# A change to a kernel

A Trainium2 kernel in Tile. Each change is traced through the code before it is run; then its result is given, and at the end why.

## The reference

~~~python
import numpy as np
import jax
import jax.numpy as jnp
def _softmax(x, axis=-1):
    return jax.nn.softmax(x, axis=axis)
def _gelu(x):
    return jax.nn.gelu(x, approximate=True)
def _silu(x):
    return jax.nn.silu(x)
def _sigmoid(x):
    return jax.nn.sigmoid(x)
def _layernorm(x, axis=-1, eps=1e-05):
    m = jnp.mean(x, axis=axis, keepdims=True)
    v = jnp.var(x, axis=axis, keepdims=True)
    return (x - m) / jnp.sqrt(v + eps)
def _scatter_add(tgt, idx, src, axis=0):
    return tgt.at[idx].add(src)
def _segment_sum(src, seg, n):
    return jax.ops.segment_sum(src, seg, n)
kernel_name = 'mk_sandwich_d1_jaxref_r8_67650f'
def setup_inputs(seed: int=0):
    np.random.seed(seed)
    _w = jnp.asarray
    def _L0_attn_setup():
        import jax, jax.numpy as jnp
        import numpy as np
        B, T, C = (4, 512, 256)
        key = jax.random.key(seed)
        k0, k1, k2, k3 = jax.random.split(key, 4)
        s = 0.02
        x = jax.random.normal(k0, (B, T, C), jnp.float32)
        W_act = jax.random.normal(k1, (C, 2 * C), jnp.float32) * s
        W_val = jax.random.normal(k2, (C, C), jnp.float32) * s
        W_rec = jax.random.normal(k3, (C, 2 * C), jnp.float32) * s
        return {'x': x, 'W_act': W_act, 'W_val': W_val, 'W_rec': W_rec}
    _L0_attn_in = _L0_attn_setup()
    def _L0_ffn_setup():
        import jax, jax.numpy as jnp
        import numpy as np
        B, S, H = (2, 64, 256)
        E, I, K = (64, 176, 6)
        NS = 2
        SH_I = I * NS
        key = jax.random.key(seed)
        ks = jax.random.split(key, 6)
        s = 0.02
        return {'hidden_states': jax.random.normal(ks[0], (B, S, H), jnp.float32), 'gate_w': jax.random.normal(ks[1], (E, H), jnp.float32) * s, 'experts_w1': jax.random.normal(ks[2], (E, I, H), jnp.float32) * s, 'experts_w2': jax.random.normal(ks[3], (E, H, I), jnp.float32) * s, 'shared_gate_up': jax.random.normal(ks[4], (2 * SH_I, H), jnp.float32) * s, 'shared_down': jax.random.normal(ks[5], (H, SH_I), jnp.float32) * s}
    _L0_ffn_in = _L0_ffn_setup()
    _d = {'L0_attn_x': _L0_attn_in['x'], 'L0_attn_W_act': _L0_attn_in['W_act'], 'L0_attn_W_val': _L0_attn_in['W_val'], 'L0_attn_W_rec': _L0_attn_in['W_rec'], 'L0_ffn_gate_w': _L0_ffn_in['gate_w'], 'L0_ffn_experts_w1': _L0_ffn_in['experts_w1'], 'L0_ffn_experts_w2': _L0_ffn_in['experts_w2'], 'L0_ffn_shared_gate_up': _L0_ffn_in['shared_gate_up'], 'L0_ffn_shared_down': _L0_ffn_in['shared_down']}
    _x0 = _d['L0_attn_x']
    _d['L0_attn_x'] = jax.random.normal(jax.random.fold_in(jax.random.key(seed), 1), (2, 512, 256), dtype=_x0.dtype)
    del _x0
    return _d
def reference(L0_attn_x, L0_attn_W_act, L0_attn_W_val, L0_attn_W_rec, L0_ffn_gate_w, L0_ffn_experts_w1, L0_ffn_experts_w2, L0_ffn_shared_gate_up, L0_ffn_shared_down):
    def _L0_attn_ref(x, W_act, W_val, W_rec):
        import jax, jax.numpy as jnp
        import numpy as np
        B, T, C = (4, 512, 256)
        Bx, Tx, Cx = x.shape
        shifted = jnp.concatenate([jnp.zeros_like(x[:, :1]), x[:, :-1]], axis=1)
        ct = jnp.concatenate([shifted, x], axis=-1)
        xv = jax.nn.sigmoid(jax.nn.relu(jnp.einsum('btk,ck->btc', ct, W_act)))
        z = xv.reshape(Bx, Tx, Cx // 2, 2)
        re, im = (z[..., 0], z[..., 1])
        mag = jnp.sqrt(re * re + im * im)
        m = jax.lax.cummax(mag, axis=1)
        re, im = (re / m, im / m)
        def cmul(a, b):
            ar, ai = a
            br, bi = b
            return (ar * br - ai * bi, ar * bi + ai * br)
        re_p, im_p = jax.lax.associative_scan(cmul, (re, im), axis=1)
        kv = jnp.stack([re_p, im_p], axis=-1).reshape(Bx, Tx, Cx)
        r = jax.nn.sigmoid(jax.nn.relu(jnp.einsum('btk,ck->btc', ct, W_rec)))
        return jnp.einsum('btk,ck->btc', kv, W_val) * r ** 4
    def _L0_ffn_ref(hidden_states, gate_w, experts_w1, experts_w2, shared_gate_up, shared_down):
        import jax, jax.numpy as jnp
        import numpy as np
        B, S, H = (2, 64, 256)
        E, I, K = (64, 176, 6)
        NS = 2
        SH_I = I * NS
        orig_shape = hidden_states.shape
        x = hidden_states.reshape(-1, orig_shape[-1])
        router_logits = x @ gate_w.T
        probs = jax.nn.softmax(router_logits, axis=-1)
        topk_w, topk_idx = jax.lax.top_k(probs, K)
        topk_w = topk_w / jnp.sum(topk_w, axis=-1, keepdims=True)
        combine = jnp.sum(jax.nn.one_hot(topk_idx, E, dtype=x.dtype) * topk_w[..., None], axis=1)
        h = jax.nn.silu(jnp.einsum('th,eih->tei', x, experts_w1))
        y = jnp.einsum('tei,ehi->teh', h, experts_w2)
        routed_out = jnp.einsum('teh,te->th', y, combine)
        gu = x @ shared_gate_up.T
        g, u = jnp.split(gu, 2, axis=-1)
        shared_out = jax.nn.silu(g) * u @ shared_down.T
        return (routed_out + shared_out).reshape(orig_shape)
    x = L0_attn_x
    x = x + _layernorm(_L0_attn_ref(_layernorm(x, axis=-1), L0_attn_W_act, L0_attn_W_val, L0_attn_W_rec), axis=-1)
    x = x + _layernorm(_L0_ffn_ref(_layernorm(x, axis=-1), L0_ffn_gate_w, L0_ffn_experts_w1, L0_ffn_experts_w2, L0_ffn_shared_gate_up, L0_ffn_shared_down), axis=-1)
    return x
_drawn_inputs = setup_inputs
def setup_inputs(seed=0):
    import zlib
    import numpy as np
    out = dict(_drawn_inputs(seed))
    spreads = {}
    factors = {}
    for name, (base, spread) in spreads.items():
        noise = np.random.default_rng([zlib.crc32(name.encode()), seed]).standard_normal(out[name].shape)
        drawn = base * np.exp(spread * noise) if base else spread * noise
        out[name] = jnp.asarray(drawn.astype(out[name].dtype))
    for name, factor in factors.items():
        out[name] = (out[name] * factor).astype(out[name].dtype)
    return out
~~~

## The kernel

This version passes the check below. Parts that the changes do not touch are left out, as marked.

~~~python
from contextlib import ExitStack
import concourse.bass as bass
import concourse.tile as tile
from concourse import mybir
from concourse.bass import ts
from concourse.masks import make_identity
from concourse._compat import with_exitstack
F32 = mybir.dt.float32
BF16 = mybir.dt.bfloat16
I32 = mybir.dt.int32
U32 = mybir.dt.uint32
AF = mybir.ActivationFunctionType
ALU = mybir.AluOpType
AX = mybir.AxisListType
P = 128
B, T, C = 2, 512, 256
NT = B * T
NTT = NT // P
TPB = T // P
KC = C // P
E, I, TOPK = 64, 176, 6
IB = I - P
SH = 352
EPS = 1e-5
SH_CHUNKS = [(0, 128), (128, 128), (256, 96)]
CAP = NT
NOV = NT * TOPK // P
FLOAT = 1
G = 2
NG = E // G
DEST = C + E
ROW = DEST + E
WROW = 2 * I + C
SEL = 131072.0
MAGIC = 12582912.0
NEG = -3.0e38
GONE = -3.3e38
FAR = 1048576.0
ORDERED = {mybir.EngineType.PE, mybir.EngineType.DVE, mybir.EngineType.Activation, mybir.EngineType.SP}
SYNC = mybir.DependencyInfo(mybir.DependencyClass.Sync, mybir.DependencyReason.DATA)
@with_exitstack
def block_kernel(ctx: ExitStack, tc, x, w_act, w_rec, w_val, gate, wa, wb, wb_one, sh_gu, sh_dn, out):
    nc = tc.nc
    const = ctx.enter_context(tc.tile_pool(name="const", bufs=1))
    data = ctx.enter_context(tc.tile_pool(name="data", bufs=1))
    stat = ctx.enter_context(tc.tile_pool(name="stat", bufs=4))
    FIRST, SECOND = 9, 3
    wpool = ctx.enter_context(tc.tile_pool(name="wpool", bufs=FIRST))
    dram = ctx.enter_context(tc.tile_pool(name="dram", bufs=1, space=bass.MemoryType.DRAM))
    ps = ctx.enter_context(tc.tile_pool(name="ps", bufs=7, space=bass.MemoryType.PSUM))
    mix_stack = ExitStack()
    work = mix_stack.enter_context(tc.tile_pool(name="work", bufs=2))
    mix = mix_stack.enter_context(tc.tile_pool(name="mix", bufs=1))
    x_sb = data.tile([P, NTT, C], F32, name="x_sb")
# ... lines 55 to 59 left out
    w_act_sb = mix.tile([P, 4, C], F32, name="w_act_sb")
    nc.sync.dma_start(w_act_sb, w_act.rearrange("(k p) c -> p k c", p=P))
    w_rec_sb = mix.tile([P, 4, C], F32, name="w_rec_sb")
    nc.sync.dma_start(w_rec_sb, w_rec.rearrange("(k p) c -> p k c", p=P))
    w_val_sb = mix.tile([P, 2, C], F32, name="w_val_sb")
    nc.sync.dma_start(w_val_sb, w_val.rearrange("r p c -> p r c"))
    gate_sb = const.tile([P, KC, E], F32, name="gate_sb")
    nc.sync.dma_start(gate_sb, gate.rearrange("(k p) e -> p k e", p=P))
    sh_gu_sb = const.tile([P, KC, 2 * SH], F32, name="sh_gu_sb")
    nc.sync.dma_start(sh_gu_sb, sh_gu.rearrange("(k p) j -> p k j", p=P))
    sh_dn_sb = const.tile([P, len(SH_CHUNKS), C], F32, name="sh_dn_sb")
# ... lines 71 to 73 left out
    def load_weights(g, pool):
        wa_sb = pool.tile([P, G, WROW], F32, tag="wa", name="wa_sb")
        nc.sync.dma_start(wa_sb, wa[g * G : (g + 1) * G].rearrange("g p r -> p g r"))
        wb_sb = pool.tile([G * IB, G, C], F32, tag="wb", name="wb_sb")
        nc.sync.dma_start(wb_sb, wb[g])
        weights[g] = (wa_sb, wb_sb)
    ident = const.tile([P, P], F32, name="ident")
    make_identity(nc, ident)
    eps_sb = const.tile([P, 1], F32, name="eps_sb")
    nc.gpsimd.memset(eps_sb, EPS)
    upper = const.tile([P, P], BF16, name="upper")
# ... lines 85 to 89 left out
    ones = const.tile([P, P], BF16, name="ones")
    nc.gpsimd.memset(ones, 1.0)
    big = const.tile([P, P], BF16, name="big")
# ... lines 93 to 97 left out
    iota_i = const.tile([P, P], I32, name="iota_i")
    nc.gpsimd.iota(iota_i, pattern=[[1, P]], base=0, channel_multiplier=0)
    iota_f = const.tile([P, P], F32, name="iota_f")
    nc.gpsimd.tensor_copy(iota_f, iota_i)
    part_i = const.tile([P, 1], I32, name="part_i")
    nc.gpsimd.iota(part_i, pattern=[[0, 1]], base=0, channel_multiplier=1)
    part_f = const.tile([P, 1], F32, name="part_f")
    nc.gpsimd.tensor_copy(part_f, part_i)
    where = const.tile([P, NTT, 2], BF16, name="where")
    nc.gpsimd.tensor_scalar(where[:, :, 0], iota_f[:, :NTT], 1.0, None, ALU.add)
    nc.gpsimd.tensor_copy(where[:, :, 1], part_f.to_broadcast([P, NTT]))
    ecap = const.tile([P, E], BF16, name="ecap")
    nc.gpsimd.memset(ecap, 0.0)
    nc.gpsimd.tensor_scalar(ecap[0:1, :], iota_f[0:1, :E], float(CAP), None, ALU.mult)
    blank = const.tile([P, ROW], F32, name="blank")
    nc.gpsimd.memset(blank[:, :DEST], 0.0)
    nc.gpsimd.iota(blank[:, DEST:].bitcast(I32), pattern=[[0, E]], base=int(FAR), channel_multiplier=0)
    xs_d = dram.tile([E * CAP, ROW], F32, name="xs_d")
    xs_v = xs_d.rearrange("(e r) c -> r e c", e=E)
    for e in range(0, E, 16):
        nc.sync.dma_start(xs_v[:P, e : e + 16, :], blank.unsqueeze(1).to_broadcast([P, 16, ROW]))
    tok_d = dram.tile([NT, ROW], F32, name="tok_d")
    tok_v = tok_d.rearrange("(i p) c -> p i c", p=P)
    for g in range(FIRST):
        load_weights(g, wpool)
    tok = data.tile([P, NTT, ROW], F32, name="tok")
    first_i = const.tile([P, NTT], I32, name="first_i")
# ... lines 125 to 131 left out
    first_f = const.tile([P, NTT], F32, name="first_f")
    nc.gpsimd.tensor_copy(first_f, first_i)
    y_d = dram.tile([NT * TOPK, C], F32, name="y_d")
    y_sh = data.tile([P, NTT, C], F32, name="y_sh")
    order = ExitStack()
    order.enter_context(tc.manual_schedule(engines=ORDERED))
    def inverse_root(var, n, tag):
        r = stat.tile([P, n], F32, tag=tag, name=tag)
        nc.scalar.activation(r, var, AF.Ln, bias=eps_sb)
        nc.scalar.activation(r, r, AF.Exp, scale=-0.5)
        return r
    def logs():
        nc.scalar.preload_act_table_set("natural_log_exp_and_others")
    def measured(src, mv):
        st = stat.tile([P, 6], F32, tag="st", name="st")
        nc.vector.bn_stats(st, src)
        nc.vector.bn_aggr(mv, st)
    xnT = mix.tile([P, KC, B, T + 1], F32, name="xnT")
    nc.gpsimd.memset(xnT[:, :, :, 0:1], 0.0)
    z = mix.tile([P, 2, B, T], F32, name="z")
    r4 = mix.tile([P, NTT, C], F32, name="r4")
    def first_norm(b):
        xn = work.tile([P, TPB, C], F32, tag="xn", name="xn", bufs=2)
        for i in range(0, TPB, 2):
            mv = stat.tile([P, 2, 2], F32, tag="mv", name="mv")
            for j in range(2):
                measured(x_sb[:, b * TPB + i + j, :], mv[:, j, :])
            rstd = inverse_root(mv[:, :, 1], 2, "rstd2")
            for j in range(2):
                nc.vector.tensor_scalar(
                    xn[:, i + j, :], x_sb[:, b * TPB + i + j, :], mv[:, j, 0:1], rstd[:, j : j + 1],
                    ALU.subtract, ALU.mult,
                )
        return xn
    H = T // 2
    def to_channels(b, u, xn):
        pt = ps.tile([P, KC, H], F32, tag="ps", name="pt")
        for k in range(KC):
            for i in range(H // P):
                nc.tensor.transpose(pt[:, k, ts(i, P)], xn[:, u * (H // P) + i, ts(k, P)], ident)
        nc.scalar.copy(xnT[:, :, b, 1 + u * H : 1 + (u + 1) * H], pt)
    sq = mix.tile([P, 2, NT], F32, name="sq")
    mm, t1 = sq[:, 0, :], sq[:, 1, :]
    cm = mix.tile([P, NT], F32, name="cm")
    rm = mix.tile([P, NT], F32, name="rm")
    def project_z(b, u):
        pz = ps.tile([P, 2, H], F32, tag="ps", name="pz")
        for ri in range(2):
            for kk in range(4):
                o = u * H + kk // KC
                nc.tensor.matmul(
                    pz[:, ri, :],
                    w_act_sb[:, kk, ts(ri, P)],
                    xnT[:, kk % KC, b, o : o + H],
                    start=(kk == 0),
                    stop=(kk == 3),
                )
        zu = z[:, :, b, ts(u, H)]
        nc.scalar.activation(zu, pz, AF.Sigmoid)
        nc.scalar.activation(sq[:, :, b * T + u * H : b * T + (u + 1) * H], zu, AF.Square)
    def project_r(b):
        for i in range(b * TPB, (b + 1) * TPB, 2):
            pr = ps.tile([P, 2, C], F32, tag="ps", name="pr")
            for j in range(2):
                t0 = ((i + j) % TPB) * P
                for kk in range(4):
                    o = t0 + kk // KC
                    nc.tensor.matmul(
                        pr[:, j, :],
                        xnT[:, kk % KC, b, o : o + P],
                        w_rec_sb[:, kk, :],
                        start=(kk == 0),
                        stop=(kk == 3),
                    )
            rr = r4[:, i : i + 2, :]
            nc.scalar.activation(rr, pr, AF.Sigmoid)
            nc.scalar.activation(rr, rr, AF.Square)
            nc.scalar.activation(rr, rr, AF.Square)
    def largest(b, u, n):
        lo = b * T + u * n
        s = slice(lo, lo + n)
        nc.vector.tensor_scalar(t1[:, s], t1[:, s], 0.25, None, ALU.max)
        nc.vector.scalar_tensor_tensor(mm[:, s], mm[:, s], 0.25, t1[:, s], ALU.max, ALU.add)
        yield
        nc.vector.tensor_tensor_scan(
            cm[:, s], mm[:, s], mm[:, s], cm[:, lo - 1 : lo] if u else 0.0, ALU.max, ALU.max
        )
        nc.scalar.activation(t1[:, s], cm[:, s], AF.Ln)
        nc.scalar.activation(rm[:, s], t1[:, s], AF.Exp, scale=-0.5)
        nc.scalar.activation(t1[:, s], rm[:, s], AF.Square)
        yield
    def divide(b, u, n):
        s = slice(b * T + u * n, b * T + (u + 1) * n)
        nc.vector.scalar_tensor_tensor(mm[:, s], t1[:, s], -0.5, cm[:, s], ALU.mult, ALU.mult)
        nc.vector.scalar_tensor_tensor(rm[:, s], mm[:, s], 1.5, rm[:, s], ALU.add, ALU.mult)
        yield
        zu = z[:, :, b, ts(u, n)]
        nc.vector.scalar_tensor_tensor(
            zu, zu, 0.5, rm[:, s].unsqueeze(1).to_broadcast([P, 2, n]), ALU.max, ALU.mult
        )
        yield
    def times(dst, low):
        shape = list(dst.shape)
        m = mix.tile([P, 2 * T], F32, tag="m", name="m", bufs=2)
        size = 1
        for d in shape[2:]:
            size *= d
        halves = []
        for u in range(2):
            h = m[:, u * T : u * T + 2 * size]
            if len(shape) == 3:
                h = h.rearrange("p (r n) -> p r n", r=2)
            else:
                h = h.rearrange("p (r n h) -> p r n h", r=2, n=shape[2])
            nc.vector.tensor_mul(h, dst, low[:, u : u + 1].to_broadcast(shape))
            halves.append(h)
        yield
        nc.vector.tensor_sub(dst[:, 0], halves[0][:, 0], halves[1][:, 1])
        nc.vector.tensor_add(dst[:, 1], halves[0][:, 1], halves[1][:, 0])
        yield
    LEVELS = 3
    def ups(b, u, n):
        for k in range(LEVELS):
            h = 1 << k
            v = z[:, :, b, ts(u, n)].rearrange("p r (n w) -> p r n w", w=2 * h)
            yield from times(v[:, :, :, 2 * h - 1], v[:, :, :, h - 1])
    def across(b):
        ends = z[:, :, b, :].rearrange("p r (n w) -> p r n w", w=1 << LEVELS)[:, :, :, (1 << LEVELS) - 1]
        for k in range(T.bit_length() - 1 - LEVELS):
            h = 1 << k
            v = ends.rearrange("p r (n w h) -> p r n w h", w=2, h=h)
            yield from times(v[:, :, :, 1, :], v[:, :, :, 0, h - 1 : h])
    def downs(b):
        for k in reversed(range(LEVELS)):
            h = 1 << k
            v = z[:, :, b, :].rearrange("p r (n w) -> p r n w", w=2 * h)
            yield from times(v[:, :, 1:, h - 1], v[:, :, :-1, 2 * h - 1])
    def chain(*parts):
        for part in parts:
            yield from part
    x2T = data.tile([P, KC, NT], F32, name="x2T")
    hsh = data.tile([P, len(SH_CHUNKS), NT], F32, name="hsh")
    sel = data.tile([P, NTT, E], BF16, name="sel")
    lg = data.tile([P, NTT, E + 10], F32, name="lg")
    nc.gpsimd.memset(lg[:, :, E : E + 2], NEG)
    none_sel = const.tile([P, E], BF16, name="none_sel")
    nc.gpsimd.memset(none_sel, 0.0)
    rank = data.tile([P, NTT, E], F32, name="rank")
    slot_i = data.tile([P, NTT, TOPK], I32, name="slot_i")
    shift = data.tile([P, NTT], F32, name="shift")
    cnt = ps.tile([P, E], F32, tag="cnt", name="cnt", bufs=1)
    scatters = []
    def values(b):
        pvs = []
        for i in range(0, TPB, 2):
            pv = ps.tile([P, 2, C], F32, tag="ps", name="pv")
            for j in range(2):
                for ri in range(2):
                    nc.tensor.matmul(
                        pv[:, j, :], z[:, ri, b, ts(i + j, P)], w_val_sb[:, ri, :],
                        start=(ri == 0), stop=(ri == 1),
                    )
                pvs.append(pv[:, j, :])
        return pvs
    def token_tile(t, pv):
        xt = x_sb[:, t, :]
        y = work.tile([P, C], F32, tag="y", name="y", bufs=4)
        nc.vector.scalar_tensor_tensor(y, r4[:, t, :], 0.0625, pv, ALU.max, ALU.mult)
        mv = stat.tile([P, 2], F32, tag="mv_y", name="mv_y")
        measured(y, mv)
        rstd = inverse_root(mv[:, 1:2], 1, "rstd_y")
        yield
        nc.vector.scalar_tensor_tensor(xt, y, rstd, xt, ALU.mult, ALU.add)
        mv2 = stat.tile([P, 2], F32, tag="mv_x", name="mv_x")
        measured(xt, mv2)
        rstd2 = inverse_root(mv2[:, 1:2], 1, "rstd_x")
        nc.vector.scalar_tensor_tensor(
            shift[:, t : t + 1], mv[:, 0:1], -1.0, rstd, ALU.mult, ALU.mult
        )
        yield
        off = stat.tile([P, 1], F32, tag="off_x", name="off_x")
        nc.vector.scalar_tensor_tensor(off, mv2[:, 0:1], -1.0, rstd2, ALU.mult, ALU.mult)
        nc.scalar.activation(tok[:, t, :C], xt, AF.Identity, bias=off, scale=rstd2)
        pt = ps.tile([P, KC, P], F32, tag="ps", name="pt")
        for k in range(KC):
            nc.tensor.transpose(pt[:, k, :], tok[:, t, ts(k, P)], ident)
        nc.scalar.copy(x2T[:, :, ts(t, P)], pt)
        pl = ps.tile([P, E], F32, tag="ps", name="pl")
        for k in range(KC):
            nc.tensor.matmul(
                pl, x2T[:, k, ts(t, P)], gate_sb[:, k, :], start=(k == 0), stop=(k == KC - 1)
            )
        lt = lg[:, t, :]
        nc.scalar.copy(lt[:, :E], pl)
        yield
        nc.vector.max(lt[:, E + 2 :], lt[:, :E])
        nc.vector.memset(lt[:, E + 8 :], NEG)
        rest = work.tile([P, E + 2], F32, tag="rest", name="rest", bufs=2)
        nc.vector.match_replace(rest, lt[:, E + 2 :], lt[:, : E + 2], GONE)
        nc.vector.tensor_scalar(sel[:, t, :], rest[:, :E], (NEG + GONE) / 2, None, ALU.is_lt)
        code = ps.tile([P, E], F32, tag="ps", name="code")
        nc.tensor.matmul(code, ones, ecap, start=True, stop=False)
        for j in range(t):
            nc.tensor.matmul(code, ones, sel[:, j, :], start=False, stop=False)
        nc.tensor.matmul(code, upper, sel[:, t, :], start=False, stop=False)
        nc.tensor.matmul(code, big, sel[:, t, :], start=False, stop=True)
        nc.tensor.matmul(cnt, ones, sel[:, t, :], start=(t == 0), stop=(t == NTT - 1))
        low = stat.tile([P, 1], F32, tag="low", name="low")
        nc.scalar.activation(low, lt[:, E + 2 : E + 3], AF.Copy, scale=-1.0)
        ex = work.tile([P, TOPK], F32, tag="ex", name="ex", bufs=2)
        tsum = stat.tile([P, 1], F32, tag="tsum", name="tsum")
        nc.scalar.activation(ex, lt[:, E + 2 : E + 8], AF.Exp, bias=low, accum_out=tsum)
        comb = tok[:, t, C:DEST]
        nc.scalar.activation(comb, lt[:, :E], AF.Exp, bias=low)
        nc.vector.tensor_tensor_scan(
            tok[:, t, DEST:].bitcast(I32), sel[:, t, :], none_sel, first_f[:, t : t + 1], ALU.add, ALU.add
        )
        yield
        nc.vector.reciprocal(tsum, tsum)
        nc.scalar.activation(comb, comb, AF.Copy, scale=tsum)
        slot = stat.tile([P, 8], F32, tag="slot", name="slot", bufs=2)
        nc.vector.max(slot, code)
        nc.vector.tensor_scalar(slot_i[:, t, :], slot[:, :TOPK], -(SEL + 1.0), None, ALU.add)
        nc.scalar.copy(rank[:, t, :], code)
        for k in range(TOPK):
            ins = nc.gpsimd.indirect_dma_start(
                out=xs_d[:, :],
                out_offset=bass.IndirectOffsetOnAxis(ap=slot_i[:, t, k : k + 1].bitcast(U32), axis=0),
                in_=tok[:, t, :],
                in_offset=None,
            ).ins
            tc.declare_no_dep(ins, group="scatters", reason="slots are distinct")
            tc.add_to_no_dep_group("scatters", ins)
            scatters.append(ins)
        yield
    COURSE = [int(c) for c in "01020130101212232333"]
    def token_tiles(b, fill, late, count):
        pvs = values(b)
        gens = [token_tile(b * TPB + i, pvs[i]) for i in range(TPB)]
        for n, i in enumerate(COURSE):
            next(gens[i])
            if n >= late:
                for _ in range(count):
                    next(fill, None)
    def shared_up(j, b):
        o, n = SH_CHUNKS[j]
        pg = ps.tile([P, T], F32, tag="ps", name="pg")
        pu = ps.tile([P, T], F32, tag="ps", name="pu")
        for pp, off in ((pg, o), (pu, SH + o)):
            for k in range(KC):
                nc.tensor.matmul(
                    pp[:n, :],
                    sh_gu_sb[:, k, off : off + n],
                    x2T[:, k, ts(b, T)],
                    start=(k == 0),
                    stop=(k == KC - 1),
                )
        nc.scalar.activation(hsh[:n, j, ts(b, T)], pg[:n, :], AF.Silu)
        return pu
    def shared_mul(j, b, pu):
        n = SH_CHUNKS[j][1]
        hT = hsh[:n, j, ts(b, T)]
        nc.vector.tensor_mul(hT, hT, pu[:n, :])
    def shared_down(b):
        for i in range(0, TPB, 2):
            psh = ps.tile([P, 2, C], F32, tag="ps", name="psh")
            for u in range(2):
                for j, (o, n) in enumerate(SH_CHUNKS):
                    nc.tensor.matmul(
                        psh[:, u, :],
                        hsh[:n, j, ts(b * TPB + i + u, P)],
                        sh_dn_sb[:n, j, :],
                        start=(j == 0),
                        stop=(j == len(SH_CHUNKS) - 1),
                    )
            nc.scalar.copy(y_sh[:, b * TPB + i : b * TPB + i + 2, :], psh)
    def in_one_go(steps):
        for _ in steps:
            pass
    logs()
    xn = first_norm(0)
    to_channels(0, 0, xn)
    xn1 = first_norm(1)
    project_z(0, 0)
    to_channels(0, 1, xn)
    logs()
    in_one_go(largest(0, 0, H))
    in_one_go(divide(0, 0, H))
    in_one_go(ups(0, 0, H))
    project_z(0, 1)
    logs()
    in_one_go(largest(0, 1, H))
    in_one_go(divide(0, 1, H))
    in_one_go(ups(0, 1, H))
    for u in range(2):
        to_channels(1, u, xn1)
        project_z(1, u)
    project_r(0)
    project_r(1)
    in_one_go(chain(across(0), downs(0)))
    logs()
    fill = chain(largest(1, 0, T), divide(1, 0, T), ups(1, 0, T), across(1), downs(1))
    token_tiles(0, fill, 11, 4)
    nc.sync.dma_start(tok_v[:, :TPB, :], tok[:, :TPB, :])
    homes = [cm[:, :T], rm[:, :T], mm[:, :T]]
    for j in range(len(SH_CHUNKS)):
        pu = shared_up(j, 0)
        n = SH_CHUNKS[j][1]
        nc.scalar.copy(homes[j][:n], pu[:n, :])
    in_one_go(fill)
    logs()
    token_tiles(1, iter(()), 0, 0)
    nc.sync.dma_start(tok_v[:, TPB:, :], tok[:, TPB:, :])
    for j in range(len(SH_CHUNKS)):
        shared_mul(j, 0, homes[j])
    for j in range(len(SH_CHUNKS)):
        shared_mul(j, 1, shared_up(j, 1))
    shared_down(0)
    shared_down(1)
    for t in range(NTT):
        nc.scalar.activation(x_sb[:, t, :], x_sb[:, t, :], AF.Identity, bias=shift[:, t : t + 1])
    mix_stack.close()
    moe = ctx.enter_context(tc.tile_pool(name="moe", bufs=1))
    hstack = ExitStack()
    wpool2 = hstack.enter_context(tc.tile_pool(name="wpool2", bufs=SECOND))
    hpool = hstack.enter_context(tc.tile_pool(name="hpool", bufs=2))
    for g in range(FIRST, FIRST + SECOND):
        load_weights(g, wpool2)
    cnt_sb = moe.tile([P, E], F32, name="cnt_sb")
    nc.vector.tensor_copy(cnt_sb, cnt)
    ext = moe.tile([P, E], F32, name="ext")
    nc.vector.tensor_scalar(ext, cnt_sb, 1.0, 1.0 / P, ALU.max, ALU.mult)
    nc.vector.tensor_scalar(ext, ext, -64.5 / P, MAGIC, ALU.add, ALU.add)
    nc.vector.tensor_scalar(ext, ext, -MAGIC, None, ALU.add)
    ovi = moe.tile([P, E], F32, name="ovi")
    nc.vector.tensor_tensor_scan(ovi, ext, ext, 0.0, ALU.add, ALU.max)
    base = moe.tile([P, E], F32, name="base")
    nc.vector.tensor_sub(base, ext, ovi)
    nc.vector.tensor_scalar(base, base, float(P), float(P), ALU.mult, ALU.add)
    total = moe.tile([P, 1], I32, name="total")
    nc.vector.tensor_scalar(total, ovi[:, E - 1 : E], -float(FLOAT), 0.0, ALU.add, ALU.max)
    ovr = moe.tile([P, E], F32, name="ovr")
    nc.vector.tensor_scalar(ovr, ovi, -float(FLOAT), None, ALU.add)
    off = moe.tile([P, E], F32, name="offr")
    nc.vector.tensor_scalar(off, base, float(FLOAT * P), None, ALU.add)
    def further(now, f):
        eid = stat.tile([P, 1], F32, tag="eid", name="eid")
        at = stat.tile([P, E], F32, tag="at", name="at")
        nc.vector.tensor_scalar(at, now, 0.0, None, ALU.is_le, ALU.add, accum_out=eid)
        nc.vector.tensor_scalar(eid, eid, float(E - 1), None, ALU.min)
        one = hpool.tile([P, E], F32, tag="one", name="one")
        nc.vector.tensor_scalar(one, iota_f[:, :E], eid, None, ALU.is_equal)
        ia = stat.tile([P, 1], I32, tag="ia", name="ia")
        nc.vector.scalar_tensor_tensor(ia, eid, float(P), part_f, ALU.mult, ALU.add)
        ib = stat.tile([P, 1], I32, tag="ib", name="ib")
        nc.vector.scalar_tensor_tensor(ib, eid, float(IB), part_f, ALU.mult, ALU.add)
        pick = hpool.tile([P, NTT, E], F32, tag="pick", name="pick", bufs=1)
        start = stat.tile([P, 1], F32, tag="start", name="start")
# ... lines 490 to 493 left out
        at_slot = stat.tile([P, NTT], F32, tag="at_slot", name="at_slot")
        nc.vector.tensor_reduce(at_slot, pick, AX.X, ALU.add)
        nc.vector.tensor_scalar(at_slot, at_slot, start, -(SEL + 1.0), ALU.subtract, ALU.add)
        tab = ps.tile([P, 2], F32, tag="ps", name="tab")
        for i in range(NTT):
            place = hpool.tile([P, P], BF16, tag="place", name="place", bufs=2)
            nc.vector.tensor_scalar(place, iota_f, at_slot[:, i : i + 1], None, ALU.is_equal)
            nc.tensor.matmul(tab, place, where[:, i, :], start=(i == 0), stop=(i == NTT - 1))
        tab_sb = stat.tile([P, 2], F32, tag="tab_sb", name="tab_sb")
        nc.vector.tensor_copy(tab_sb, tab)
        row = stat.tile([P, 1], F32, tag="row", name="row")
# ... lines 505 to 507 left out
        none = stat.tile([P, 1], F32, tag="none", name="none")
        nc.vector.tensor_scalar(none, row, 1.0, FAR, ALU.is_lt, ALU.mult)
        src = stat.tile([P, 1], I32, tag="src", name="src")
        nc.vector.scalar_tensor_tensor(src, row, -float(P), none, ALU.add, ALU.add)
        wa_f = hpool.tile([P, WROW], F32, tag="wa_f", name="wa_f", bufs=1)
# ... lines 513 to 518 left out
        wb_f = hpool.tile([IB, C], F32, tag="wb_f", name="wb_f", bufs=1)
# ... lines 520 to 525 left out
        xg = hpool.tile([P, ROW], F32, tag="xg_f", name="xg_f", bufs=1)
# ... lines 527 to 536 left out
        two = hpool.tile([P, E], F32, tag="two", name="two", bufs=1)
        nc.vector.tensor_mul(two, xg[:, C:DEST], one)
        wt = stat.tile([P, 1], F32, tag="wt", name="wt")
        nc.vector.tensor_reduce(wt, two, AX.X, ALU.add)
        nc.vector.tensor_mul(two, xg[:, DEST:].bitcast(I32), one)
        to = stat.tile([P, 1], F32, tag="to", name="to")
        nc.vector.tensor_reduce(to, two, AX.X, ALU.add)
        to_i = stat.tile([P, 1], I32, tag="to_i", name="to_i")
        nc.vector.tensor_copy(to_i, to)
        yield
        px = ps.tile([P, KC, P], F32, tag="ps", name="px")
        for k in range(KC):
            nc.tensor.transpose(px[:, k, :], xg[:, ts(k, P)], ident)
        xT = hpool.tile([P, KC, P], F32, tag="xT_f", name="xT_f", bufs=1)
        nc.vector.tensor_copy(xT, px)
        yield
        ph = ps.tile([P, I], F32, tag="ps", name="ph")
        for k in range(KC):
            nc.tensor.matmul(ph, xT[:, k, :], wa_f[:, ts(k, I)], start=(k == 0), stop=(k == KC - 1))
        h = hpool.tile([P, I], F32, tag="h_f", name="h_f", bufs=1)
        nc.scalar.activation(h, ph, AF.Silu)
        yield
        pt = ps.tile([P, 2, P], F32, tag="ps", name="pht")
        nc.tensor.transpose(pt[:, 0, :], h[:, :P], ident)
        nc.tensor.transpose(pt[:IB, 1, :], h[:, P:], ident)
        hT = hpool.tile([P, 2, P], F32, tag="hT_f", name="hT_f", bufs=1)
# ... lines 563 to 565 left out
        py = ps.tile([P, C], F32, tag="ps", name="py")
        nc.tensor.matmul(py, hT[:, 0, :], wa_f[:, 2 * I :], start=True, stop=False)
        nc.tensor.matmul(py, hT[:IB, 1, :], wb_f, start=False, stop=True)
        y = hpool.tile([P, C], F32, tag="y_f", name="y_f", bufs=1)
        nc.scalar.activation(y, py, AF.Copy, scale=wt)
        collect(y, to_i)
        yield
    def after_scatters(ins):
        for w in scatters:
            tc.add_manual_dep(ins, w.name, SYNC, reason="reads what every scatter wrote")
    puts = []
    def collect(y, rows):
        ins = nc.gpsimd.indirect_dma_start(
            out=y_d[:, :],
            out_offset=bass.IndirectOffsetOnAxis(ap=rows.bitcast(U32), axis=0),
            in_=y,
            in_offset=None,
            bounds_check=TOPK * NT - 1,
            oob_is_err=False,
        ).ins
        tc.declare_no_dep(ins, group="puts", reason="rows of y_d are disjoint")
        tc.add_to_no_dep_group("puts", ins)
        puts.append(ins)
    def load(g):
        xg = hpool.tile([P, G, ROW], F32, tag="xg", name="xg", bufs=5)
        after_scatters(nc.sync.dma_start(xg, xs_v[:P, g * G : (g + 1) * G, :]).ins)
        return xg
    def turn(xg, g):
        px = ps.tile([P, G, KC, P], F32, tag="ps", name="px")
        for q in range(G):
            for k in range(KC):
                nc.tensor.transpose(px[:, q, k, :], xg[:, q, ts(k, P)], ident)
        cols = hpool.tile([P, 2, G], F32, tag="cols", name="cols", bufs=12)
        flat = xg.rearrange("p q r -> p (q r)")
        for u, o in enumerate((C + g * G, DEST + g * G)):
            nc.vector.tensor_copy(cols[:, u, :].bitcast(I32), flat[:, o : o + ROW + 2 : ROW + 1].bitcast(I32))
        xT = hpool.tile([P, G, KC, P], F32, tag="xT", name="xT")
        nc.vector.tensor_copy(xT, px)
        return xT, cols
    def up(xT, w1s):
        ph = ps.tile([P, G, I], F32, tag="ps", name="ph")
        for q, w1 in enumerate(w1s):
            for k in range(KC):
                nc.tensor.matmul(
                    ph[:, q, :], xT[:, q, k, :], w1[:, ts(k, I)], start=(k == 0), stop=(k == KC - 1)
                )
        h = hpool.tile([P, G * I], F32, tag="h", name="h")
        nc.scalar.activation(h[:, : G * P].rearrange("p (q c) -> p q c", q=G), ph[:, :, :P], AF.Silu)
        nc.scalar.activation(h[:, G * P :].rearrange("p (q c) -> p q c", q=G), ph[:, :, P:], AF.Silu)
        return h
    def turn_h(h):
        pt = ps.tile([P, G + 1, P], F32, tag="ps", name="pht")
        for q in range(G):
            nc.tensor.transpose(pt[:, q, :], h[:, ts(q, P)], ident)
        nc.tensor.transpose(pt[: G * IB, G, :], h[:, G * P :], ident)
        hT = hpool.tile([P, G + 1, P], F32, tag="hT", name="hT")
        nc.vector.tensor_copy(hT[:, :G, :], pt[:, :G, :])
        nc.vector.tensor_copy(hT[: G * IB, G, :], pt[: G * IB, G, :])
        return hT
    def down(hT, w2s, wts, rows):
        py = ps.tile([P, G, C], F32, tag="ps", name="py")
        for q, (w2a, w2b) in enumerate(w2s):
            nc.tensor.matmul(py[:, q, :], hT[:, q, :], w2a, start=True, stop=False)
            nc.tensor.matmul(py[:, q, :], hT[: G * IB, G, :], w2b, start=False, stop=True)
        y = hpool.tile([P, G, C], F32, tag="y", name="y", bufs=6)
        for q in range(G):
            nc.scalar.activation(y[:, q, :], py[:, q, :], AF.Copy, scale=wts[q])
            collect(y[:, q, :], rows[q])
    floats = []
    for f in range(FLOAT):
        now, at = ovi, base
        if f:
            now = moe.tile([P, E], F32, tag="now", name="now")
            nc.vector.tensor_scalar(now, ovi, -float(f), None, ALU.add)
            at = moe.tile([P, E], F32, tag="off", name="off")
# ... lines 641 to 643 left out
    def float_step(n):
        f, step = divmod(n - 2, 5)
        if 0 <= f < FLOAT:
            next(floats[f])
    AHEAD = 4
# ... lines 649 to 676 left out
    count = stat.tile([P, 1], I32, tag="count", name="count")
# ... lines 678 to 684 left out
    tpool = ctx.enter_context(tc.tile_pool(name="tpool", bufs=3))
# ... lines 686 to 688 left out
    for i in range(NTT):
        yks[i] = tpool.tile([P, TOPK, C], F32, tag="yk", name="yk", bufs=NTT)
        for eng, o in ((nc.sync, 0), (nc.scalar, half)):
            ins = eng.dma_start(yks[i][:, o : o + half, :], y_v[:, i, o : o + half]).ins
            for w in puts:
                tc.add_manual_dep(ins, w.name, SYNC, reason="reads what every block wrote")
    def total_up(i):
        yk = yks.pop(i)
        po = pos[i] = ps.tile([P, C], F32, tag="ps", name="po")
        nc.tensor.matmul(po, ident, y_sh[:, i, :], start=True, stop=False)
        pieces = [(0, half)] if i < NTT - 2 else [(k, k + 1) for k in range(half)]
        for o, u in pieces:
            nc.vector.tensor_add(yk[:, o:u, :], yk[:, o:u, :], yk[:, half + o : half + u, :])
        for k in range(half):
            nc.tensor.matmul(po, ident, yk[:, k, :], start=False, stop=(k == half - 1))
    def measure(i):
        mv = mvs[i] = stat.tile([P, 2], F32, tag="mv_o", name="mv_o")
        st = stat.tile([P, 6], F32, tag="st", name="st")
        nc.vector.bn_stats(st, pos[i])
        nc.vector.bn_aggr(mv, st)
        rstd = rstds[i] = stat.tile([P, 1], F32, tag="rstd_o", name="rstd_o")
        nc.scalar.activation(rstd, mv[:, 1:2], AF.Sqrt, bias=eps_sb)
    def put_out(i):
        po, mv, rstd = pos.pop(i), mvs.pop(i), rstds.pop(i)
        nc.vector.reciprocal(rstd, rstd)
        o_sb = tpool.tile([P, C], F32, tag="o_sb", name="o_sb", bufs=4)
        if i < NTT - 2:
            shift = stat.tile([P, 1], F32, tag="shift", name="shift")
# ... lines 717 to 722 left out
        b, t0 = i // TPB, (i % TPB) * P
# ... lines 724 to 733 left out
def kernel(**inputs):
# ... lines 735 to 757 left out
    args = [
        nc.dram_tensor(k, v.shape, mybir.dt.from_np(v.dtype), kind="ExternalInput").ap()
        for k, v in arrays.items()
    ]
    args.append(nc.dram_tensor("out", (B, T, C), F32, kind="ExternalOutput").ap())
# ... lines 763 to 767 left out
~~~

## The check

Each version is built for the chip and then run in the instruction-level simulator with its race detector on. The run must end, and the outputs must be finite and agree with the reference within bounds. A version can fail by a data race, a semaphore race, a deadlock, NaN or inf, wrong values, a read of memory that it has not written, or a refusal by the build. The simulator fills memory that was never written with NaN and refuses most reads of bytes that still belong to an earlier tile. Tile gives a tile its slot at its first write; tiles of one tag take their slots in the order in which the code first writes them, while other ready work may be reordered; a deadlock over slots is found when the kernel is built.

## Change 1, to the kernel above

~~~diff
--- before.py
+++ after.py
@@ -146,35 +146,38 @@
         st = stat.tile([P, 6], F32, tag="st", name="st")
         nc.vector.bn_stats(st, src)
         nc.vector.bn_aggr(mv, st)
+    H = T // 2
+    NPC = NT // H
+    TPC = H // P
     xnT = mix.tile([P, KC, B, T + 1], F32, name="xnT")
     nc.gpsimd.memset(xnT[:, :, :, 0:1], 0.0)
-    z = mix.tile([P, 2, B, T], F32, name="z")
     r4 = mix.tile([P, NTT, C], F32, name="r4")
-    def first_norm(b):
-        xn = work.tile([P, TPB, C], F32, tag="xn", name="xn", bufs=2)
-        for i in range(0, TPB, 2):
-            mv = stat.tile([P, 2, 2], F32, tag="mv", name="mv")
-            for j in range(2):
-                measured(x_sb[:, b * TPB + i + j, :], mv[:, j, :])
-            rstd = inverse_root(mv[:, :, 1], 2, "rstd2")
-            for j in range(2):
-                nc.vector.tensor_scalar(
-                    xn[:, i + j, :], x_sb[:, b * TPB + i + j, :], mv[:, j, 0:1], rstd[:, j : j + 1],
-                    ALU.subtract, ALU.mult,
-                )
-        return xn
-    H = T // 2
-    def to_channels(b, u, xn):
+    zs = [mix.tile([P, 2, H + 8], F32, tag=f"z{c}", name="z") for c in range(NPC)]
+    mv1s, xns = {}, {}
+    def norm_measure(c):
+        mv = mv1s[c] = stat.tile([P, TPC, 2], F32, tag="mv", name="mv")
+        for j in range(TPC):
+            measured(x_sb[:, c * TPC + j, :], mv[:, j, :])
+    def norm_apply(c):
+        mv = mv1s.pop(c)
+        rstd = inverse_root(mv[:, :, 1], TPC, "rstd2")
+        xn = xns[c] = work.tile([P, TPC, C], F32, tag="xn", name="xn", bufs=NPC)
+        for j in range(TPC):
+            nc.vector.tensor_scalar(
+                xn[:, j, :], x_sb[:, c * TPC + j, :], mv[:, j, 0:1], rstd[:, j : j + 1],
+                ALU.subtract, ALU.mult,
+            )
+    def to_channels(c):
+        b, u = divmod(c, 2)
+        xn = xns.pop(c)
         pt = ps.tile([P, KC, H], F32, tag="ps", name="pt")
         for k in range(KC):
-            for i in range(H // P):
-                nc.tensor.transpose(pt[:, k, ts(i, P)], xn[:, u * (H // P) + i, ts(k, P)], ident)
+            for i in range(TPC):
+                nc.tensor.transpose(pt[:, k, ts(i, P)], xn[:, i, ts(k, P)], ident)
         nc.scalar.copy(xnT[:, :, b, 1 + u * H : 1 + (u + 1) * H], pt)
-    sq = mix.tile([P, 2, NT], F32, name="sq")
-    mm, t1 = sq[:, 0, :], sq[:, 1, :]
-    cm = mix.tile([P, NT], F32, name="cm")
-    rm = mix.tile([P, NT], F32, name="rm")
-    def project_z(b, u):
+    sqs, cms, rms = {}, {}, {}
+    def project_z(c):
+        b, u = divmod(c, 2)
         pz = ps.tile([P, 2, H], F32, tag="ps", name="pz")
         for ri in range(2):
             for kk in range(4):
@@ -186,59 +189,71 @@
                     start=(kk == 0),
                     stop=(kk == 3),
                 )
-        zu = z[:, :, b, ts(u, H)]
-        nc.scalar.activation(zu, pz, AF.Sigmoid)
-        nc.scalar.activation(sq[:, :, b * T + u * H : b * T + (u + 1) * H], zu, AF.Square)
-    def project_r(b):
-        for i in range(b * TPB, (b + 1) * TPB, 2):
-            pr = ps.tile([P, 2, C], F32, tag="ps", name="pr")
-            for j in range(2):
-                t0 = ((i + j) % TPB) * P
-                for kk in range(4):
-                    o = t0 + kk // KC
-                    nc.tensor.matmul(
-                        pr[:, j, :],
-                        xnT[:, kk % KC, b, o : o + P],
-                        w_rec_sb[:, kk, :],
-                        start=(kk == 0),
-                        stop=(kk == 3),
-                    )
-            rr = r4[:, i : i + 2, :]
-            nc.scalar.activation(rr, pr, AF.Sigmoid)
-            nc.scalar.activation(rr, rr, AF.Square)
-            nc.scalar.activation(rr, rr, AF.Square)
-    def largest(b, u, n):
-        lo = b * T + u * n
-        s = slice(lo, lo + n)
-        nc.vector.tensor_scalar(t1[:, s], t1[:, s], 0.25, None, ALU.max)
-        nc.vector.scalar_tensor_tensor(mm[:, s], mm[:, s], 0.25, t1[:, s], ALU.max, ALU.add)
-        yield
+            nc.scalar.activation(zs[c][:, ri, 1 : 1 + H], pz[:, ri, :], AF.Sigmoid)
+        sq = sqs[c] = mix.tile([P, 2, H], F32, tag="sq", name="sq", bufs=3)
+        nc.scalar.activation(sq, zs[c][:, :, 1 : 1 + H], AF.Square)
+    prs = {}
+    def project_r(c):
+        b, u = divmod(c, 2)
+        pr = prs[c] = ps.tile([P, TPC, C], F32, tag="ps", name="pr")
+        for j in range(TPC):
+            for kk in range(4):
+                o = u * H + j * P + kk // KC
+                nc.tensor.matmul(
+                    pr[:, j, :],
+                    xnT[:, kk % KC, b, o : o + P],
+                    w_rec_sb[:, kk, :],
+                    start=(kk == 0),
+                    stop=(kk == 3),
+                )
+    def gate_sigmoid(c):
+        pr = prs.pop(c)
+        rr = r4[:, c * TPC : (c + 1) * TPC, :]
+        nc.scalar.activation(rr, pr, AF.Sigmoid)
+        nc.scalar.activation(rr, rr, AF.Square)
+        nc.scalar.activation(rr, rr, AF.Square)
+    def gate_logs(c):
+        pr = prs.pop(c)
+        rr = r4[:, c * TPC : (c + 1) * TPC, :]
+        nc.scalar.activation(rr, pr, AF.Relu)
+        nc.scalar.activation(rr, rr, AF.Exp, scale=-1.0)
+        nc.scalar.activation(rr, rr, AF.Ln, bias=1.0)
+        nc.scalar.activation(rr, rr, AF.Exp, scale=-4.0)
+    def largest(c):
+        sq = sqs[c]
+        nc.vector.tensor_scalar(sq[:, 1, :], sq[:, 1, :], 0.25, None, ALU.max)
+        nc.vector.scalar_tensor_tensor(sq[:, 0, :], sq[:, 0, :], 0.25, sq[:, 1, :], ALU.max, ALU.add)
+        yield
+        cm = cms[c] = mix.tile([P, H], F32, tag="cm", name="cm", bufs=3)
         nc.vector.tensor_tensor_scan(
-            cm[:, s], mm[:, s], mm[:, s], cm[:, lo - 1 : lo] if u else 0.0, ALU.max, ALU.max
-        )
-        nc.scalar.activation(t1[:, s], cm[:, s], AF.Ln)
-        nc.scalar.activation(rm[:, s], t1[:, s], AF.Exp, scale=-0.5)
-        nc.scalar.activation(t1[:, s], rm[:, s], AF.Square)
-        yield
-    def divide(b, u, n):
-        s = slice(b * T + u * n, b * T + (u + 1) * n)
-        nc.vector.scalar_tensor_tensor(mm[:, s], t1[:, s], -0.5, cm[:, s], ALU.mult, ALU.mult)
-        nc.vector.scalar_tensor_tensor(rm[:, s], mm[:, s], 1.5, rm[:, s], ALU.add, ALU.mult)
-        yield
-        zu = z[:, :, b, ts(u, n)]
+            cm, sq[:, 0, :], sq[:, 0, :], cms[c - 1][:, H - 1 :] if c % 2 else 0.0, ALU.max, ALU.max
+        )
+        yield
+    def roots(c):
+        sq, cm = sqs[c], cms[c]
+        rm = rms[c] = mix.tile([P, H], F32, tag="rm", name="rm", bufs=2)
+        nc.scalar.activation(sq[:, 1, :], cm, AF.Ln)
+        nc.scalar.activation(rm, sq[:, 1, :], AF.Exp, scale=-0.5)
+        nc.scalar.activation(sq[:, 1, :], rm, AF.Square)
+    def divide(c):
+        sq, cm, rm = sqs.pop(c), cms[c], rms.pop(c)
+        nc.vector.scalar_tensor_tensor(sq[:, 0, :], sq[:, 1, :], -0.5, cm, ALU.mult, ALU.mult)
+        nc.vector.scalar_tensor_tensor(rm, sq[:, 0, :], 1.5, rm, ALU.add, ALU.mult)
+        yield
+        zc = zs[c][:, :, 1 : 1 + H]
         nc.vector.scalar_tensor_tensor(
-            zu, zu, 0.5, rm[:, s].unsqueeze(1).to_broadcast([P, 2, n]), ALU.max, ALU.mult
+            zc, zc, 0.5, rm.unsqueeze(1).to_broadcast([P, 2, H]), ALU.max, ALU.mult
         )
         yield
     def times(dst, low):
         shape = list(dst.shape)
-        m = mix.tile([P, 2 * T], F32, tag="m", name="m", bufs=2)
+        m = mix.tile([P, 2 * H], F32, tag="m", name="m", bufs=2)
         size = 1
         for d in shape[2:]:
             size *= d
         halves = []
         for u in range(2):
-            h = m[:, u * T : u * T + 2 * size]
+            h = m[:, u * H : u * H + 2 * size]
             if len(shape) == 3:
                 h = h.rearrange("p (r n) -> p r n", r=2)
             else:
@@ -250,25 +265,32 @@
         nc.vector.tensor_add(dst[:, 1], halves[0][:, 1], halves[1][:, 0])
         yield
     LEVELS = 3
-    def ups(b, u, n):
+    W = 1 << LEVELS
+    def product(c):
+        zc = zs[c]
         for k in range(LEVELS):
             h = 1 << k
-            v = z[:, :, b, ts(u, n)].rearrange("p r (n w) -> p r n w", w=2 * h)
+            v = zc[:, :, 1 : 1 + H].rearrange("p r (n w) -> p r n w", w=2 * h)
             yield from times(v[:, :, :, 2 * h - 1], v[:, :, :, h - 1])
-    def across(b):
-        ends = z[:, :, b, :].rearrange("p r (n w) -> p r n w", w=1 << LEVELS)[:, :, :, (1 << LEVELS) - 1]
-        for k in range(T.bit_length() - 1 - LEVELS):
+        if c % 2:
+            yield from times(zc[:, :, W : W + 1], zc[:, :, 0:1])
+        ends = zc[:, :, 1 : 1 + H].rearrange("p r (n w) -> p r n w", w=W)[:, :, :, W - 1]
+        for k in range(H.bit_length() - 1 - LEVELS):
             h = 1 << k
             v = ends.rearrange("p r (n w h) -> p r n w h", w=2, h=h)
             yield from times(v[:, :, :, 1, :], v[:, :, :, 0, h - 1 : h])
-    def downs(b):
+        if not c % 2:
+            nc.scalar.copy(zs[c + 1][:, :, 0:1], zc[:, :, H : H + 1])
         for k in reversed(range(LEVELS)):
             h = 1 << k
-            v = z[:, :, b, :].rearrange("p r (n w) -> p r n w", w=2 * h)
-            yield from times(v[:, :, 1:, h - 1], v[:, :, :-1, 2 * h - 1])
+            o = 0 if c % 2 else 2 * h
+            yield from times(zc[:, :, o + h : 1 + H : 2 * h], zc[:, :, o : 1 + H - h : 2 * h])
     def chain(*parts):
         for part in parts:
             yield from part
+    def in_one_go(steps):
+        for _ in steps:
+            pass
     x2T = data.tile([P, KC, NT], F32, name="x2T")
     hsh = data.tile([P, len(SH_CHUNKS), NT], F32, name="hsh")
     sel = data.tile([P, NTT, E], BF16, name="sel")
@@ -281,18 +303,15 @@
     shift = data.tile([P, NTT], F32, name="shift")
     cnt = ps.tile([P, E], F32, tag="cnt", name="cnt", bufs=1)
     scatters = []
-    def values(b):
-        pvs = []
-        for i in range(0, TPB, 2):
-            pv = ps.tile([P, 2, C], F32, tag="ps", name="pv")
-            for j in range(2):
-                for ri in range(2):
-                    nc.tensor.matmul(
-                        pv[:, j, :], z[:, ri, b, ts(i + j, P)], w_val_sb[:, ri, :],
-                        start=(ri == 0), stop=(ri == 1),
-                    )
-                pvs.append(pv[:, j, :])
-        return pvs
+    def values(c):
+        pv = ps.tile([P, TPC, C], F32, tag="ps", name="pv")
+        for j in range(TPC):
+            for ri in range(2):
+                nc.tensor.matmul(
+                    pv[:, j, :], zs[c][:, ri, 1 + j * P : 1 + (j + 1) * P], w_val_sb[:, ri, :],
+                    start=(ri == 0), stop=(ri == 1),
+                )
+        return pv
     def token_tile(t, pv):
         xt = x_sb[:, t, :]
         y = work.tile([P, C], F32, tag="y", name="y", bufs=4)
@@ -364,16 +383,17 @@
             tc.add_to_no_dep_group("scatters", ins)
             scatters.append(ins)
         yield
-    COURSE = [int(c) for c in "01020130101212232333"]
-    def token_tiles(b, fill, late, count):
-        pvs = values(b)
-        gens = [token_tile(b * TPB + i, pvs[i]) for i in range(TPB)]
-        for n, i in enumerate(COURSE):
-            next(gens[i])
-            if n >= late:
-                for _ in range(count):
-                    next(fill, None)
-    def shared_up(j, b):
+    COURSE = [(0, 0), (1, 1), (0, 0), (1, 0), (0, 0), (1, 5), (0, 0), (1, 1), (0, 0), (1, 0)]
+    def token_tiles(c, fill):
+        pv = values(c)
+        if c + 1 < NPC:
+            project_r(c + 1)
+        gens = [token_tile(c * TPC + j, pv[:, j, :]) for j in range(TPC)]
+        for j, n in COURSE:
+            next(gens[j])
+            for _ in range(n):
+                next(fill, None)
+    def shared_mm(j, b):
         o, n = SH_CHUNKS[j]
         pg = ps.tile([P, T], F32, tag="ps", name="pg")
         pu = ps.tile([P, T], F32, tag="ps", name="pu")
@@ -386,12 +406,7 @@
                     start=(k == 0),
                     stop=(k == KC - 1),
                 )
-        nc.scalar.activation(hsh[:n, j, ts(b, T)], pg[:n, :], AF.Silu)
-        return pu
-    def shared_mul(j, b, pu):
-        n = SH_CHUNKS[j][1]
-        hT = hsh[:n, j, ts(b, T)]
-        nc.vector.tensor_mul(hT, hT, pu[:n, :])
+        return pg, pu
     def shared_down(b):
         for i in range(0, TPB, 2):
             psh = ps.tile([P, 2, C], F32, tag="ps", name="psh")
@@ -405,47 +420,71 @@
                         stop=(j == len(SH_CHUNKS) - 1),
                     )
             nc.scalar.copy(y_sh[:, b * TPB + i : b * TPB + i + 2, :], psh)
-    def in_one_go(steps):
+    raw = mix.tile([P, 2, len(SH_CHUNKS), T], F32, name="raw")
+    def shared_raw(j):
+        n = SH_CHUNKS[j][1]
+        for u, p in enumerate(shared_mm(j, 0)):
+            nc.scalar.copy(raw[:n, u, j, :], p[:n, :])
+    logs()
+    norm_measure(0)
+    norm_apply(0)
+    to_channels(0)
+    for c in (1, 2):
+        norm_measure(c)
+        norm_apply(c)
+    project_z(0)
+    norm_measure(3)
+    to_channels(1)
+    to_channels(2)
+    logs()
+    in_one_go(largest(0))
+    roots(0)
+    norm_apply(3)
+    in_one_go(divide(0))
+    project_z(1)
+    project_z(2)
+    to_channels(3)
+    project_r(0)
+    gate_sigmoid(0)
+    project_z(3)
+    first = product(0)
+    for _ in range(8):
+        next(first)
+    for steps in (largest(1), largest(2)):
         for _ in steps:
-            pass
+            next(first)
+            next(first)
+    in_one_go(first)
     logs()
-    xn = first_norm(0)
-    to_channels(0, 0, xn)
-    xn1 = first_norm(1)
-    project_z(0, 0)
-    to_channels(0, 1, xn)
-    logs()
-    in_one_go(largest(0, 0, H))
-    in_one_go(divide(0, 0, H))
-    in_one_go(ups(0, 0, H))
-    project_z(0, 1)
-    logs()
-    in_one_go(largest(0, 1, H))
-    in_one_go(divide(0, 1, H))
-    in_one_go(ups(0, 1, H))
-    for u in range(2):
-        to_channels(1, u, xn1)
-        project_z(1, u)
-    project_r(0)
-    project_r(1)
-    in_one_go(chain(across(0), downs(0)))
-    logs()
-    fill = chain(largest(1, 0, T), divide(1, 0, T), ups(1, 0, T), across(1), downs(1))
-    token_tiles(0, fill, 11, 4)
+    roots(1)
+    fill = chain(divide(1), product(1))
+    token_tiles(0, fill)
+    gate_logs(1)
+    in_one_go(fill)
+    roots(2)
+    fill = chain(divide(2), product(2))
+    token_tiles(1, fill)
     nc.sync.dma_start(tok_v[:, :TPB, :], tok[:, :TPB, :])
-    homes = [cm[:, :T], rm[:, :T], mm[:, :T]]
-    for j in range(len(SH_CHUNKS)):
-        pu = shared_up(j, 0)
-        n = SH_CHUNKS[j][1]
-        nc.scalar.copy(homes[j][:n], pu[:n, :])
+    gate_logs(2)
+    for j in range(2):
+        shared_raw(j)
     in_one_go(fill)
-    logs()
-    token_tiles(1, iter(()), 0, 0)
+    in_one_go(largest(3))
+    roots(3)
+    fill = chain(divide(3), product(3))
+    token_tiles(2, fill)
+    gate_logs(3)
+    shared_raw(2)
+    in_one_go(fill)
+    token_tiles(3, iter(()))
     nc.sync.dma_start(tok_v[:, TPB:, :], tok[:, TPB:, :])
-    for j in range(len(SH_CHUNKS)):
-        shared_mul(j, 0, homes[j])
-    for j in range(len(SH_CHUNKS)):
-        shared_mul(j, 1, shared_up(j, 1))
+    for j, (o, n) in enumerate(SH_CHUNKS):
+        nc.scalar.activation(hsh[:n, j, :T], raw[:n, 0, j, :], AF.Silu)
+        nc.vector.tensor_mul(hsh[:n, j, :T], hsh[:n, j, :T], raw[:n, 1, j, :])
+    for j, (o, n) in enumerate(SH_CHUNKS):
+        pg, pu = shared_mm(j, 1)
+        nc.scalar.activation(hsh[:n, j, T:], pg[:n, :], AF.Silu)
+        nc.vector.tensor_mul(hsh[:n, j, T:], hsh[:n, j, T:], pu[:n, :])
     shared_down(0)
     shared_down(1)
     for t in range(NTT):
~~~

### Trace

1. Hunks in order.
- Norm and transposes: work is cut into NPC = 4 pieces of H = 256 tokens, TPC = 2. `z` becomes four tiles `zs[c]` [P,2,264], tags z0..z3. `xn` becomes [P,2,C] with bufs 4.
- `sq`, `cm` and `rm` become per-piece tiles with bufs 3, 3 and 2.
- `project_z`: the Sigmoid now sits inside the `ri` loop. `project_r` holds its PSUM tile in `prs`. `gate_sigmoid` and `gate_logs` are split off.
- Scan: `largest`, `roots`, `divide` and `product`, with a carry in column 0. `m` shrinks to 2*H.
- `values`, `COURSE` and `token_tiles` work per piece; the shared expert gains `raw` [P,2,3,T].
- Main sequence rewritten.

2. Inputs of the matmuls. `to_channels(c)` writes `xnT` columns 1+u*256 to 256+u*256. `project_z(0)` reads columns 0..255 and 1..256; column 0 has the memset and `to_channels(0)` precedes it. `project_z(1)` reads 256..511 and 257..512, after `to_channels(1)`. Piece 2 repeats piece 0 in batch 1, and `to_channels(3)` comes before `project_z(3)`. `project_r(1)`, j = 1, kk = 2 reads 385..512, which is written. Each `xns` and `mv1s` entry is stored before its pop.

3. PSUM in `project_z`. Can ACT read `pz[:, 0, :]` while PE writes `pz[:, 1, :]`? Both halves lie in one 2 KiB bank, and the Trainium skill's PSUM page makes such an overlap a collision error. Tile serializes any same-bank pair of two engines within a tensor, so the ri = 1 matmul waits for the Sigmoid of ri = 0. ACT reads only what PE wrote earlier in program order, so there is no cycle. The ri = 1 `start` clears bits, not data, and group 0 is already finished. The cost is time only.

4. Ups, with data for token t in column t+1. k = 0: dst is every second column from column 2, size 128; `m[:, u*256 : u*256+256]` exactly fills its half. k = 1 has 64 and k = 2 has 32. After them column 8 holds tokens 0..7.
For odd c, `times(zc[:, :, W : W + 1], zc[:, :, 0:1])` puts the carry into column 8, shape [P,2,1], size 1. `ends` has 32 entries, and `H.bit_length() - 1 - LEVELS` = 9-1-3 = 5 levels, which is 2^5 = 32.

5. Downs, odd c (o = 0). h = 4: dst 4,12,..,252 (32); low 0,8,..,248 (32, since the stop is 253). h = 2: dst 2..254 (64), low 0..252 (64). h = 1: dst 1..255 (128), low 0..254 (128). Column 4 holds tokens 0..3 and takes the carry, as it must.
Even c (o = 2h). h = 4: dst 12..252 (31), low 8..248 (31). h = 1: dst 3..255, low 2..254, 127 each. Column 0 of an even piece is never read, and neither are columns 257..263.

6. Who writes column 0 of odd pieces? `nc.scalar.copy(zs[c + 1][:, :, 0:1], zc[:, :, H : H + 1])` runs after the across levels, when column 256 is the full product of the even piece. Piece 0 finishes in `in_one_go(first)` before `fill = chain(divide(1), product(1))` is drawn. Piece 2 is drained before `divide(3)`. `divide` writes columns 1..256 only, so the carry survives it.

7. Does `next(first)` without a default run dry? product(0) yields 6+10+6 = 22 times; 8 + 2*2*2 = 16 are drawn there. It does not. Product(1) with divide(1) yields 2+24 = 26, of which `COURSE` takes 7 and `in_one_go` the rest.

8. The running maximum. c = 1 and c = 3 start from `cms[c - 1][:, H - 1 :]`, shape [P,1]; c = 0 and 2 start from 0.0. largest(1) and largest(2) come after largest(0), and largest(3) after largest(2). roots(c) follows largest(c), and divide(c) follows roots(c). `sqs.pop(c)` happens at divide's first draw, after all other uses.

9. Slot rotation under ordered engines.
- `sq` has 3 slots: the fourth tile, in `project_z(3)`, needs sq 0, whose last access is in divide(0), emitted earlier.
- `cm` has 3: cm 3 needs cm 0, last read by largest(1).
- `rm` has 2: roots(2) needs rm 0, and roots(3) needs rm 1; both divides are complete by then.
- `m` has 2, and only one product is active at a time.

10. PSUM slots: 7 for tag "ps", plus `cnt`. In `token_tiles(0)` the order is pv, pr(1), then pt, pl, pt, pl, code, code: eight writes. When the last is written, pv has been read by both first steps (`COURSE` entries 0 and 1), and the pt and pl copies precede it. Only pr and the first code stay live. gate_logs(1) releases pr before the next `project_r`. gate_logs(2) comes before `shared_raw(0)`, and gate_logs(3) before `shared_raw(2)`. Every slot wait points at an instruction emitted earlier, so no cycle is seen.

11. `COURSE` gives each of the two generators five steps, matching the five yields of `token_tile`. Code for tile t reads `sel[:, j]`, j < t, written earlier: entry 6 before entry 7. `cnt` starts at t = 0 and stops at t = 7.

12. Gate values. `gate_logs` computes exp(-4 ln(1+exp(-relu p))) = sigmoid(relu p)^4. Piece 0 omits Relu, but max with 0.0625 in `token_tile` restores it, because sigmoid(0)^4 = 0.0625. `bias=1.0` is an immediate; the skill's ScalarE page allows immediate bias. Whether the builder keeps a constant for it is not printed. Each `r4` piece is written before its token tiles.

13. Shared expert. `raw[:n]` is written for all j at u = 0 and 1 before the final loop reads the same `[:n]`. `x2T` columns 0..511 are complete after `token_tiles(1)`. The final Silu and `tensor_mul` read SBUF with at most one PSUM input, and `pu` keeps its bank until read.

14. Space in the first phase, bytes per partition. mix: 4096+4096+2048+8224+8192 unchanged, then zs 8448, sq 6144, cm 3072, rm 2048, m 4096, raw 12288: 62752, against 59424 before. data 54816, printed const about 13504, wpool 9*6912 = 62208, work 12928, printed stat tags about 4416. The sum is about 210624 of about 212,800. The growth is 3328 and about 2.2 KiB remains, less any tiles in the omitted lines. It fits as printed, narrowly.

15. Removed names. `homes`, `mm`, `t1`, `z`, `shared_up` and `shared_mul` have no remaining printed use. `tok_v[:, :TPB, :]` is stored after pieces 0 and 1, and the second half after piece 3; these cover tokens 0..3 and 4..7. The omitted parts of later functions cannot be checked.

16. Weighing. No ordering, index or value fault was found. The riskiest new access is the odd pieces' read of column 0, closed by the `nc.scalar.copy` into `zs[c + 1]` before that piece is drawn. The residual risks are the narrow SBUF margin and the constant bias at build time. The forecast is a pass.

Verdict before the run: it passes the check (chance of passing: 83 in 100).

### Result

The version passed the check. It also gave the right result on a Trainium2 chip.

## Why change 1 passed

A near version gave wrong values:

~~~text
output 0 (2, 512, 256): relative error 8.608e-01 (under 2e-2 is asked for); farthest at (1, 5, 211): -7.845632553100586 for 7.240617275238037
~~~

From that version to this one:

~~~diff
--- before.py
+++ after.py
@@ -458,16 +458,20 @@
     logs()
     roots(1)
-    token_tiles(0, chain(divide(1), fill := product(1)))
+    fill = chain(divide(1), product(1))
+    token_tiles(0, fill)
     gate_logs(1)
     in_one_go(fill)
     roots(2)
-    token_tiles(1, chain(divide(2), fill := product(2)))
+    fill = chain(divide(2), product(2))
+    token_tiles(1, fill)
     nc.sync.dma_start(tok_v[:, :TPB, :], tok[:, :TPB, :])
     gate_logs(2)
     for j in range(2):
         shared_raw(j)
-    in_one_go(chain(fill, largest(3)))
+    in_one_go(fill)
+    in_one_go(largest(3))
     roots(3)
-    token_tiles(2, chain(divide(3), fill := product(3)))
+    fill = chain(divide(3), product(3))
+    token_tiles(2, fill)
     gate_logs(3)
     shared_raw(2)
~~~

The place that could most easily have broken is the hand-over of a half-drawn scan. `COURSE` takes 7 draws from `fill`: 2 for `divide(1)` and 5 of the 24 in `product(1)`. The other 19 must be emitted by `in_one_go(fill)`. This holds because `fill = chain(divide(1), product(1))` names the whole chain, so it stays alive after `token_tiles(0, fill)` returns.

The near version bound only the inner generator: `chain(divide(1), fill := product(1))`. The chain's last reference ends with `token_tiles`. By Python's generator rule (CPython), the dropped chain is closed, and its `yield from part` closes `product(1)` too. `in_one_go(fill)` then emits nothing, without an error. Pieces 1, 2 and 3 stop after the multiplies of the third ups level.

The message fits: (1, 5, 211) lies in piece 2, and there token 5 would hold only the product of tokens 4 and 5. No read of unwritten memory is reported because the odd carry `times(zc[:, :, W : W + 1], zc[:, :, 0:1])` comes after the 6 ups draws and is not reached, so the unwritten column 0 of `zs[3]` is not read. The message names no generator; the differing lines do.

The trace in hindsight. The forecast was right. Step 7 decided it: 2+24 = 26 draws, "of which `COURSE` takes 7 and `in_one_go` the rest", recounted as 19. Step 6 relied on the same draining for the carry. Neither named generator lifetime, the point where the near version broke.

One word in step 15: the two stores cover token tiles 0..3 and 4..7, of 128 tokens each, not "tokens 0..3 and 4..7"; its conclusion stands. The sums recount: 62752 and 59424 for mix, 210624 in all, about 2,200 bytes left.

Step 14 rested on omitted tiles and step 12 left open whether the builder keeps a constant for `bias=1.0`; the pass settles the risk in both, as the build accepted space and bias. Step 15's doubt about omitted later functions is settled too. The chip run gave the right result with the PSUM order of step 3.

To carry over. Where a kernel's emission is split over Python generators and one is drained in two places, check that the same outer generator is held by a name between them: dropping a chain closes the part it is delegating to, and the remaining instructions are silently left out.
